# A change to a kernel

A Trainium2 kernel in raw Bass. Each change is traced through the code before it is run; then its result is given, and at the end why.

## The inputs

From the reference program:

~~~python
kernel_name = 'mk_perceiver_d1_seqx_r4_5a2f39'
~~~

The reference program's inputs, by name, type and shape:

~~~text
x: float32 [2, 256, 512]
ctx_2048: float32 [2, 4096, 512]
itok_BxS_0_1023: int32 [2, 256]
L0_xattn_W_kvc: float32 [512, 128]
L0_xattn_W_dq: float32 [512, 192]
L0_xattn_W_uq: float32 [192, 2048]
L0_xattn_W_qr: float32 [192, 1024]
L0_xattn_W_uk: float32 [128, 2048]
L0_xattn_W_kr: float32 [128, 64]
L0_xattn_W_uv: float32 [128, 2048]
L0_xattn_W_o: float32 [2048, 512]
L0_attn_Wq: float32 [512, 1024]
L0_attn_Wk: float32 [512, 512]
L0_attn_Wv: float32 [512, 512]
L0_attn_Wo: float32 [1024, 512]
L0_ffn_w_gate: float32 [1408, 512]
L0_ffn_w_up: float32 [1408, 512]
L0_ffn_w_down: float32 [512, 1408]
L0_ffn_up_reorder_index: int32 [512]
L0_ffn_down_reorder_index: int32 [1408]
~~~

## The kernel

This version passes the check below. Parts that the changes do not touch are left out, as marked.

~~~python
from contextlib import ExitStack, contextmanager
import numpy as np
import concourse.bass as bass
from concourse import mybir
F32 = mybir.dt.float32
BF16 = mybir.dt.bfloat16
I32 = mybir.dt.int32
U32 = mybir.dt.uint32
ALU = mybir.AluOpType
ACT = mybir.ActivationFunctionType
AX = mybir.AxisListType
P = 128
B, S, D = 2, 256, 512
LK = 4096
NT = B * S // P
TPB = S // P
DC = D // P
H, HD, KVC, QC, R = 16, 128, 128, 192, 64
QLO, QHI = P, QC - P
LOOKBACK = 8
WIN = LOOKBACK + 1
GQ = P // H
NG = P // GQ
# ... lines 24 to 27 left out
NH, NKV, AD = 16, 8, 64
REP = NH // NKV
# ... lines 30 to 32 left out
FI = 1408
FT = FI // NT
FCH = [(0, 128), (128, 128), (256, 96)]
NFC = NT * len(FCH)
FP8_MAX = 448.0
EPS = 1e-5
class Line:
    def __init__(self, name, sem, step):
        self.name, self.sem, self.step, self.n, self.base = name, sem, step, 0, 0
# ... lines 42 to 44 left out
class Counter:
# ... lines 46 to 50 left out
        self.eng = {"PE": nc.tensor, "ACT": nc.scalar, "DVE": nc.vector, "POOL": nc.gpsimd, "SP": nc.sync}
# ... lines 52 to 54 left out
    def line(self, name, step, software=False):
        assert not self.stack, "a line has to be made outside of the loops"
        ln = Line(name, self.es.enter_context(self.nc.semaphore("s_" + name)), step)
# ... lines 58 to 66 left out
    def done(self, line, ins, *gates):
        ln = self.lines[line]
        ins.then_inc(ln.sem, ln.step)
        ln.n += ln.step
        m = Mark(ln, ln.n, self.path)
        for g in gates:
            g.opened[-1][line] = m
        return m
    def wait(self, engs, *gates):
        for e in engs.split():
            for g in gates:
                for d in range(len(g.opened) - 1, -1, -1):
                    for m in g.opened[d].values():
                        self.wait_mark(e, m)
                    if g.opened[d]:
                        break
                    if d > 0:
                        for m in self.plan["opened"].get(self.stack[d - 1][0], {}).get(g.name, {}).values():
                            self.wait_mark(e, m, prev=True)
    def wait_mark(self, eng, mark, prev=False):
        key = (eng, mark.line.name, mark.path, prev)
        if self.seen.get(key, -1) >= mark.n:
            return
        self.seen[key] = mark.n
        ln = self.lines[mark.line.name]
        v = mark.n + ln.base
        active = {x[0]: x[1] for x in self.stack}
        expr = None
        for lp in mark.path:
            k = self.plan["K"].get(lp, {}).get(mark.line.name, 0)
            if lp in active:
                if k:
                    expr = active[lp] * k if expr is None else expr + active[lp] * k
            else:
                v += (self.iters[lp] - 1) * k
        if prev:
            v -= self.plan["K"].get(mark.path[-1], {}).get(mark.line.name, 0)
        self.eng[eng].wait_ge(ln.sem, v if expr is None else expr + v)
        if eng == "SP":
            self.hold(eng)
# ... lines 107 to 110 left out
    def loop(self, name, n):
        if self.stack:
            self.hold(*self.eng)
        start = {k: ln.n for k, ln in self.lines.items()}
        with self.nc.Fori(0, n) as i:
            self.iters[name] = n
            self.stack.append((name, i))
            self.seen = {}
            for g in self.gates:
                g.opened.append({})
            yield i
            self.new["opened"][name] = {}
            for g in self.gates:
                inner = g.opened.pop()
                if inner:
                    self.new["opened"][name][g.name] = inner
                    g.opened[-1].update(inner)
            self.stack.pop()
            self.seen = {}
        ks = {}
        for k, ln in self.lines.items():
            d = ln.n - start.get(k, ln.n)
            ks[k] = d
            ln.n += d * (n - 1)
        self.new["K"][name] = ks
# ... lines 136 to 143 left out
        self.full, self.free = Gate(c, name + " full"), Gate(c, name + " free")
    def __getitem__(self, k):
        return self.t[k]
class Ring:
    def __init__(self, bufs):
        self.bufs, self.i, self.depth = bufs, 0, None
    def take(self):
        c = self.bufs[0].c
        if self.depth != c.path:
            self.depth, self.i = c.path, 0
        b = self.bufs[self.i % len(self.bufs)]
        self.i += 1
        return b
def build(nc, a, out, plan):
    with ExitStack() as es:
        c = Counter(nc, es, plan)
        T, A, V, G, SP = nc.tensor, nc.scalar, nc.vector, nc.gpsimd, nc.sync
        def sb(name, shape, dt=F32, scope=None):
            return Buf(c, name, (scope or es).enter_context(nc.sbuf_tensor(name, shape, dt)))
        banks = Ring([Buf(c, f"ps{i}", es.enter_context(nc.psum_tensor(f"ps{i}", [P, 512], F32))) for i in range(7)])
        psO = Buf(c, "psO", es.enter_context(nc.psum_tensor("psO", [P, 512], F32)))
# ... lines 165 to 169 left out
        def load(buf, dst, src, eng="SP"):
            ln = dma_line(buf)
            h = c.eng[eng]
            with nc.allow_non_contiguous_dma(reason="strided weight or index layouts"):
                return c.done(ln, h.dma_start(dst, src), buf.full)
        wait, done = c.wait, c.done
        turn = [0]
        def evac(dst, dst_ap, bank, bank_ap, eng=None):
            if eng is None:
                eng = ("ACT", "DVE")[turn[0] % 2]
                turn[0] += 1
            wait(eng, bank.full)
            if eng == "ACT":
                ins = A.activation(dst_ap, bank_ap, ACT.Copy)
            else:
                ins = V.tensor_copy(dst_ap, bank_ap)
            return done(eng, ins, dst.full, bank.free)
        ident = sb("ident", [P, P])
# ... lines 188 to 196 left out
        def layer_norm(xin, st=st, hN=hN):
            wait("DVE", x1.full)
            wait("POOL", half.full)
# ... lines 200 to 205 left out
            done("DVE", V.tensor_scalar(st[:, 8:9], st[:, 7:8], EPS, None, ALU.add), st.full)
            wait("POOL", st.full)
            done("POOL", G.tensor_tensor(st[:, 9:10], st[:, 8:9], half[:], ALU.pow), st.full)
            wait("DVE", hN.free)
            wait("DVE", st.full)
            done("DVE", V.tensor_scalar(hN[:], xin, st[:, 6:7], st[:, 9:10], ALU.subtract, ALU.mult), hN.full, st.free, x1.free)
        def transpose_h():
# ... lines 213 to 215 left out
            wait("PE", ident.full)
# ... lines 217 to 221 left out
        def matmuls(parts, *gates):
            for o, terms in parts:
                for n, (l, rh) in enumerate(terms):
                    ins = T.matmul(o, l, rh, start=n == 0, stop=n == len(terms) - 1)
            return done("PE", ins, *gates)
        def rope(ps, heads, cs, sn, ra, rb, dst, dst_ap):
# ... lines 228 to 235 left out
            done("DVE", V.tensor_tensor(av, xv, cs.unsqueeze(1).to_broadcast([P, heads, AD]), ALU.mult), ra.full)
            for d0, s0 in ((0, hf), (hf, 0)):
                m = done("DVE", V.tensor_tensor(bv[:, :, d0:d0 + hf], xv[:, :, s0:s0 + hf],
                                              sn[:, d0:d0 + hf].unsqueeze(1).to_broadcast([P, heads, hf]), ALU.mult), rb.full, ps.free)
            wait("POOL", ra.full)
            wait("POOL", rb.full)
            done("POOL", G.tensor_tensor(dst_ap.rearrange("p (h c d) -> p h c d", h=heads, c=2),
                                       av.unsqueeze(2).to_broadcast([P, heads, 2, AD]),
                                       bv.unsqueeze(2).to_broadcast([P, heads, 2, AD]), ALU.add), dst.full, ra.free, rb.free)
        with ExitStack() as xs:
# ... lines 246 to 248 left out
            vo = xsb("vo", [P, H * D])
# ... lines 250 to 271 left out
            done("DVE", V.tensor_copy(seg[:, 0:NT], segi[:]), seg.full)
            wait("DVE", seg.full)
            done("DVE", V.tensor_copy(seg[:, NT:NT + 1], seg[:, 0:1]), seg.full)
            wait("DVE", seg.full)
            done("DVE", V.tensor_scalar(beg[:], seg[:], -float(LOOKBACK), 0.0, ALU.add, ALU.max), beg.full)
            wait("DVE", beg.full)
            done("DVE", V.tensor_scalar(beg[:], beg[:], float(LK - WIN), None, ALU.min), beg.full)
            wait("DVE", beg.full)
            done("DVE", V.tensor_tensor(upos[:], seg[:, 0:NT], beg[:, 0:NT], ALU.subtract), upos.full)
            def gather(t):
# ... lines 282 to 284 left out
                done("DVE", V.tensor_tensor(idxc[:], beg[:, bass.ds(t, 1)], bstart[:, bass.ds(t, 1)], ALU.add), idxc.full)
                done("DVE", V.tensor_copy(idxr[:], beg[:, bass.ds(t, 1)]), idxr.full)
                for buf, idx, src in ((cg, idxc, a["ctx"].rearrange("b s d -> (b s) d")), (rt, idxr, a["ktab"])):
                    ln = dma_line(buf, software=True)
                    wait("POOL", buf.free)
                    wait("POOL", idx.full)
                    c.hold("POOL")
                    done(ln, G.indirect_dma_start(buf[:], None, src, bass.IndirectOffsetOnAxis(ap=idx[:, 0:1], axis=0)),
                         buf.full, idx.free)
            gather(0)
            done("POOL", G.memset(g_hi[:], 0.0), g_hi.full)
            done("POOL", G.memset(wqr_hi[:], 0.0), wqr_hi.full)
            done("POOL", G.memset(msk[:], 0.0), msk.full)
            wait("DVE", ident.full)
# ... lines 299 to 339 stand in the diff
                        matmuls([(pg[:, 0:P], [(t[:, 0:P], t[:, QC:QC + P])]),
                                 (pg[0:QHI, P:2 * P], [(t[:, P:QC], t[:, QC:QC + P])])], pg.full, t.free)
# ... lines 342 to 355 stand in the diff
            load(x1, x1[:].rearrange("p (t d) -> p t d", t=NT), a["x"].rearrange("b (t p) d -> p (b t) d", p=P))
            load(tab, tab[:].rearrange("p (t d) -> p t d", t=NT), a["qtab"].rearrange("(t p) d -> p t d", p=P))
            load(wkvc, wkvc[:].rearrange("p (k n) -> p k n", k=DC), a["W_kvc"].rearrange("(k p) n -> p k n", p=P))
            load(wkr, wkr[:, 0:R], a["W_kr"])
            load(wkr, wkr[:, R:R + R // 2], a["W_kr"][:, R // 2:R])
            load(wkr, wkr[:, R + R // 2:2 * R], a["W_kr"][:, 0:R // 2])
            load(wqr_lo, wqr_lo[:], a["W_qr"][0:QLO, :])
            wait("SP", wqr_hi.full)
            load(wqr_hi, wqr_hi[0:QHI, :], a["W_qr"][QLO:QC, :])
            for e in ("PE", "ACT", "DVE", "POOL", "SP"):
                for o in ("PE", "ACT", "DVE"):
                    c.wait_mark(e, Mark(c.lines[o], c.lines[o].n, ()))
            load(wq, wq[:].rearrange("p (k n) -> p k n", k=DC), a["Wq"].rearrange("(k p) n -> p k n", p=P))
            qc = xsb("qc", [P, 2 * P])
            ct = Ring([xsb(f"ct{i}", [P, DC * 3 * P]) for i in range(2)])
# ... lines 371 to 373 left out
            kn = xsb("kn", [P, NG * KVC])
            pt = Ring([xsb(f"pt{i}", [P, 4 * P]) for i in range(2)])
            pr = Ring([xsb(f"pr{i}", [P, 4 * GK]) for i in range(4)])
            sm = Ring([xsb(f"sm{i}", [P, 12]) for i in range(4)])
            qa = xsb("qa", [P, P * H])
            qr = xsb("qr", [P, P * H])
# ... lines 380 to 393 stand in the diff
                xin = x1[:, bass.ds(ti * D, D)]
                wait("PE", psO.free, oc.full, vo.full)
                ov = oc[:].rearrange("p (q h) -> p h q", h=H)
                matmuls([(psO[:], [(ov[:, h, :], vo[:, h * D:(h + 1) * D]) for h in range(H)])], psO.full, oc.free)
                wait("DVE", psO.full)
                done("DVE", V.tensor_tensor(xin, psO[:], xin, ALU.add), x1.full, psO.free)
            def cross_attention(ti, last=None):
                wait("PE", cg.full)
                wait("ACT DVE", kc.free)
                def window_transposes(s):
                    cb = ct.take()
# ... lines 405 to 415 left out
                def key_latents(s, cb):
# ... lines 417 to 420 left out
                    src = ps[:, 0:3 * P].rearrange("p (j g q) -> p j g q", j=3, g=NG)
# ... lines 422 to 425 left out
                for s in range(WIN // 3):
                    ahead = window_transposes(s + 1) if s + 1 < WIN // 3 else None
# ... lines 428 to 434 left out
                done("DVE", V.tensor_scalar(mtmp[:, 0:GK], pat[:, GK:], uc, NEG, ALU.is_gt, ALU.mult), mtmp.full)
                done("DVE", V.tensor_scalar(mtmp[:, GK:], pat[:, GK:], uc, -float(LOOKBACK), ALU.subtract, ALU.is_lt), mtmp.full)
                wait("DVE", mtmp.full)
                done("DVE", V.scalar_tensor_tensor(mtmp[:, GK:], mtmp[:, GK:], NEG, mtmp[:, 0:GK], ALU.mult, ALU.add), mtmp.full)
                wait("DVE", mtmp.full)
                done("DVE", V.tensor_tensor(msk[:, 0:GK], mtmp[:, GK:], pat[:, 0:GK], ALU.add), msk.full, mtmp.free)
# ... lines 441 to 458 left out
                wait("ACT", qc.free)
                evac(qc, qc[:, 0:P], pq, pq[:, 0:P], "ACT")
                evac(qc, qc[0:QHI, P:2 * P], pq, pq[0:QHI, P:2 * P], "ACT")
                wait("PE", qc.full)
                wait("PE", wqr_lo.full)
                wait("PE", wqr_hi.full)
                wait("POOL", qn.free)
# ... lines 466 to 489 left out
                    done("DVE", V.tensor_tensor(kr[:, s * 3 * P:(s + 1) * 3 * P], ps[:, 0:3 * P],
                                              rtT[:, s * 3 * P:(s + 1) * 3 * P], ALU.mult), kr.full, ps.free, rtT.free)
# ... lines 492 to 505 left out
                def scores(n):
# ... lines 507 to 515 left out
                    pv = p[:].rearrange("p (g k) -> p g k", g=4)
# ... lines 517 to 519 left out
                    done("DVE", V.tensor_reduce(s[:, 0:4], sv, AX.X, ALU.max), s.full)
                    wait("DVE", s.full)
                    done("DVE", V.tensor_tensor(pv, sv, s[:, 0:4].unsqueeze(2).to_broadcast([P, 4, GK]), ALU.subtract), p.full, ps.free)
# ... lines 523 to 525 left out
                    done("DVE", V.tensor_reduce(s[:, 4:8], pv, AX.X, ALU.add), s.full)
                    wait("DVE", s.full)
                    done("DVE", V.reciprocal(s[:, 8:12], s[:, 4:8]), s.full)
                    wait("POOL", s.full)
                    wait("POOL", p.full)
                    done("POOL", G.tensor_tensor(pv, pv, s[:, 8:12].unsqueeze(2).to_broadcast([P, 4, GK]), ALU.mult), p.full, s.free)
                    return p
                def weights_transposed(n, p):
# ... lines 534 to 540 left out
                    evac(q, q[0:GK, :], ps, ps[0:GK, :], "ACT")
                    return q
                def values(n, q):
                    ps = banks.take()
# ... lines 545 to 547 left out
                    evac(oc, oc[:, n * 512:(n + 1) * 512], ps, ps[:], "DVE")
                def key_rows(n):
                    ps = banks.take()
                    wait("PE", ps.free)
                    for i in range(4):
                        g = 4 * n + i
# ... lines 554 to 559 stand in the diff
                    ps_.append(scores(n))
                    key_rows(n)
                if last is not None:
                    output_projection(last)
                wait("ACT DVE", oc.free)
                wait("PE", kn.full)
                q = weights_transposed(0, ps_[0])
                for n in range(4):
                    ahead = weights_transposed(n + 1, ps_[n + 1]) if n < 3 else None
                    values(n, q)
                    q = ahead
            cross_attention(0)
            with c.loop("tiles", NT - 1) as i:
                cross_attention(i + 1, i)
            output_projection(NT - 1)
        for e in ("PE", "ACT", "DVE", "POOL", "SP"):
            for o in ("PE", "ACT", "DVE", "POOL", "d_cg", "d_rt"):
                c.wait_mark(e, Mark(c.lines[o], c.lines[o].n, ()))
        qwg = sb("qwg", [P, DC * FI], BF16)
        qwu = sb("qwu", [P, DC * FI], BF16)
        qwd = sb("qwd", [P, NFC * D], BF16)
        wsg = sb("wsg", [P, FI])
        wsu = sb("wsu", [P, FI])
        wsd = sb("wsd", [P, D])
        identb = sb("identb", [P, P], BF16)
# ... lines 585 to 591 stand in the diff
            top, mul, inv, sc = (s[0:rows, i * 2:i * 2 + segs] for i in range(4))
            wait("DVE", src.full, s.free)
            done("DVE", V.tensor_reduce(top, sv, AX.X, ALU.max, apply_absolute_value=True), s.full)
            wait("DVE", s.full)
            done("DVE", V.reciprocal(inv, top), s.full)
            wait("DVE", s.full)
            done("DVE", V.tensor_scalar(mul, inv, FP8_MAX, None, ALU.mult), s.full)
            done("DVE", V.tensor_scalar(sc, top, 1.0 / FP8_MAX, None, ALU.mult), s.full)
        def quant_scale(src, src_ap, segs, y, y_ap, s, *gates):
            rows = src_ap.shape[0]
            sv = src_ap.rearrange("p (s n) -> p s n", s=segs)
            yv = y_ap.rearrange("p (s n) -> p s n", s=segs)
            mul = s[0:rows, 2:2 + segs]
            wait("ACT", src.full, s.full, y.free)
            for i in range(segs):
                done("ACT", A.activation(yv[:, i], sv[:, i], ACT.Copy, scale=mul[:, i:i + 1]), y.full, src.free, s.free, *gates)
        def quant_magic(y, y_ap, m, m_ap):
            wait("DVE", y.full, m.free)
            done("DVE", V.tensor_scalar(m_ap.bitcast(U32), y_ap.bitcast(U32), 0x7F800000, 0x00400000,
                                        ALU.bitwise_and, ALU.bitwise_or), m.full)
            wait("DVE", m.full)
            done("DVE", V.tensor_scalar(m_ap, m_ap, 1.5 * 2.0 ** -6, 2.0 ** 20, ALU.max, ALU.mult), m.full)
            wait("POOL", m.full, y.full)
            done("POOL", G.tensor_tensor(y_ap, y_ap, m_ap, ALU.add), y.full)
        def quant_out(y, y_ap, m, m_ap, dst, dst_ap):
            wait("DVE", y.full, m.full, dst.free)
            done("DVE", V.tensor_tensor(dst_ap, y_ap, m_ap, ALU.subtract), dst.full, y.free, m.free)
        def diagonal(s, scale_ap, rows, dg):
            wait("DVE", dg.free, s.full, ident.full)
            done("DVE", V.tensor_scalar(dg[0:rows, 0:rows], ident[0:rows, 0:rows], scale_ap, None, ALU.mult), dg.full, s.free)
        def spread(dg, rows, dst, dst_ap):
            ps = banks.take()
            wait("PE", ps.free, dg.full, ones.full)
            matmuls([(ps[:, 0:rows], [(ones[0:rows, :], dg[0:rows, 0:rows])])], ps.full, dg.free)
            evac(dst, dst_ap, ps, ps[:, 0:rows], "ACT")
        with ExitStack() as ss:
            ssb = lambda n, s, d=F32: sb(n, s, d, ss)
            wk, wv = ssb("wk", [P, DC * NKV * AD]), ssb("wv", [P, DC * NKV * AD])
            wao = ssb("wao", [P, 8 * D])
            sn = ssb("sn", [P, NH * 2 * AD])
            kn2 = ssb("kn2", [P, NKV * P])
            sa, sbb = ssb("sa", [P, 512]), ssb("sbb", [P, 512])
            qT = ssb("qT", [P, NH * S])
            kT = ssb("kT", [P, NKV * S])
            v1 = ssb("v1", [P, TPB * NKV * VW])
            px = Ring([ssb(f"px{i}", [P, 3 * REP * P]) for i in range(2)])
            tri = ssb("tri", [P, P])
            rden = Ring([ssb(f"rden{i}", [P, 2 * REP]) for i in range(2)])
            yn = ssb("yn", [P, TPB * NH * AD])
            yT = ssb("yT", [P, NH * AD])
            wr = [ssb(f"wr{i}", [P, FI]) for i in range(4)]
            wm = ssb("wm", [P, FI])
            wsc = [ssb(f"wsc{i}", [P, 8]) for i in range(3)]
            di = [ssb(f"di{i}", [P, 1], I32) for i in range(4)]
            wb = ssb("wb", [P, FI], BF16)
            dgs = [ssb(f"dg{i}", [P, P]) for i in range(2)]
            for buf in di:
                dma_line(buf)
            for buf in wr:
                if buf is wr[len(FCH)]:
                    c.line("d_" + buf.name, 16)
                else:
                    c.line("g_" + buf.name, 16, software=True)
            load(wk, wk[:].rearrange("p (k n) -> p k n", k=DC), a["Wk"].rearrange("(k p) n -> p k n", p=P))
            load(wv, wv[:].rearrange("p (k n) -> p k n", k=DC), a["Wv"].rearrange("(k p) n -> p k n", p=P))
# ... lines 657 to 667 stand in the diff
                o, n = FCH[s] if s < len(FCH) else (None, P)
                return ti, o, n, wr[p % 4], wm, wsc[p % 3]
            def fetch_index(b, p):
                ti, o, n, _, _, _ = piece(b, p)
                if o is not None:
                    d = di[p % 4]
                    wait("SP", d.free)
                    load(d, d[0:n, :], a["d_idx"].rearrange("(n o) -> n o", o=1)[bass.ds(ti * FT + o, n), :])
            def fetch(b, p):
                ti, o, n, w, _, _ = piece(b, p)
                if o is None:
                    wait("SP", w.free)
                    done("d_" + w.name, SP.dma_start(w[:], a["w_down"][bass.ds(ti * P, P), :]), w.full)
                    return
                d = di[p % 4]
                wait("POOL", w.free, d.full)
# ... lines 684 to 703 left out
            def piece_transpose(b, p):
                ti, o, n, _, _, s = piece(b, p)
                if o is None:
                    spread(dgs[0], P, wsd, wsd[:, bass.ds(ti * P, P)])
                    wait("PE", wb.full, identb.full)
                    for i in range(NT):
# ... lines 710 to 715 left out
                        qv = qwd[:].rearrange("p (c o) -> p c o", o=D)
                        pv = pb[:, 0:3 * P].rearrange("p (s o) -> p s o", s=3)
                        evac(qwd, qv[:, 3 * i:3 * i + 2, bass.ds(ti * P, P)], ps, pv[:, 0:2, :], "ACT")
                        evac(qwd, qv[0:FCH[2][1], 3 * i + 2, bass.ds(ti * P, P)], ps, pv[0:FCH[2][1], 2, :], "ACT")
                    return
                for i, (qw, ws) in enumerate(((qwg, wsg), (qwu, wsu))):
                    spread(dgs[i], n, ws, ws[:, bass.ds(ti * FT + o, n)])
                    ps = banks.take()
                    wait("PE", ps.free, wb.full, identb.full)
                    pb = ps[:].bitcast(BF16)
                    for k in range(DC):
                        ins = T.transpose(pb[:, k * P:k * P + n], wb[0:n, i * D + k * P:i * D + (k + 1) * P], identb[0:n, 0:n])
                    done("PE", ins, ps.full, wb.free)
                    evac(qw, qw[:].rearrange("p (k m) -> p k m", k=DC)[:, :, bass.ds(ti * FT + o, n)], ps,
                         pb[:, 0:DC * P].rearrange("p (k m) -> p k m", k=DC)[:, :, 0:n], "ACT")
            with c.loop("batches", B) as b:
                def slot(k, step=lambda: None):
                    if 0 <= k - 1 < NPC:
                        piece_scale(b, k - 1)
                    if 0 <= k - 3 < NPC:
                        piece_transpose(b, k - 3)
                    if 0 <= k - 2 < NPC:
                        piece_out(b, k - 2)
                    if k + 2 < NPC:
                        fetch(b, k + 2)
                    if 0 <= k - 1 < NPC:
                        piece_magic(b, k - 1)
                    if k < NPC:
                        piece_top(b, k)
                    step()
                    if k + 3 < NPC:
                        fetch_index(b, k + 3)
                def project(t, between):
                    ti = b * TPB + t
                    cos, sin = tab[:, bass.ds(ti * P, AD)], tab[:, bass.ds(ti * P + AD, AD)]
                    wait("PE", hT.full, wq.full)
                    wait("POOL", sn.free)
# ... lines 753 to 764 left out
                    done("DVE", V.tensor_tensor(ko[:, :, 0:AD], kv, cos.unsqueeze(1).to_broadcast([P, NKV, AD]), ALU.mult), kn2.full)
                    for d0, s0 in ((0, AD // 2), (AD // 2, 0)):
                        done("DVE", V.tensor_tensor(ko[:, :, AD + d0:AD + d0 + AD // 2], kv[:, :, s0:s0 + AD // 2],
                                                    sin[:, d0:d0 + AD // 2].unsqueeze(1).to_broadcast([P, NKV, AD // 2]), ALU.mult), kn2.full, ps.free)
# ... lines 769 to 774 left out
                    for src, dst, quads in ((kn2, kT, 2), (sn, qT, 4)):
                        wait("PE", src.full)
# ... lines 777 to 786 left out
                wait("ACT DVE", qT.free, kT.free, v1.free)
# ... lines 788 to 800 left out
                wait("PE", v1.full)
                wait("DVE", yn.free)
                def att_scores(kh):
                    q3 = qT[:, kh * REP * S:(kh + 1) * REP * S].rearrange("p (r q) -> p r q", r=REP)
                    p0 = banks.take()
                    wait("PE", p0.free)
                    matmuls([(p0[:], [(kT[:, kh * S:kh * S + P], qT[:, kh * REP * S:(kh + 1) * REP * S])])], p0.full, kT.free, qT.free)
                    p1 = banks.take()
                    wait("PE", p1.free)
                    matmuls([(p1[:, 0:REP * P], [(kT[:, kh * S + P:(kh + 1) * S], q3[:, :, P:S])])], p1.full, kT.free, qT.free)
                    x = px.take()
                    wait("ACT", x.free)
                    wait("ACT", p0.full)
                    done("ACT", A.activation(x[:, 0:REP * S], p0[:], ACT.Tanh, scale=ASCALE / SOFTCAP), x.full, p0.free)
                    wait("ACT", p1.full)
                    done("ACT", A.activation(x[:, REP * S:], p1[:, 0:REP * P], ACT.Tanh, scale=ASCALE / SOFTCAP), x.full, p1.free)
                    wait("ACT", x.full)
                    done("ACT", A.activation(x[:], x[:], ACT.Exp, scale=SOFTCAP), x.full)
                    wait("POOL", x.full)
                    wait("POOL", tri.full)
                    d0 = x[:, 0:REP * S].rearrange("p (r q) -> p r q", r=REP)[:, :, 0:P]
                    d1 = x[:, REP * S:].rearrange("p (r q) -> p r q", r=REP)
                    for d in (d0, d1):
                        done("POOL", G.tensor_tensor(d, d, tri[:].unsqueeze(1).to_broadcast([P, REP, P]), ALU.mult), x.full)
                    return x
                def att_values(kh, x):
                    y = banks.take()
                    wait("PE", y.free)
                    wait("PE", x.full)
                    va, vb = v1[:, kh * VW:(kh + 1) * VW], v1[:, (NKV + kh) * VW:(NKV + kh + 1) * VW]
                    parts = [(y[:, r * VW:(r + 1) * VW], [(x[:, r * S:r * S + P], va)]) for r in range(REP)]
                    parts += [(y[:, (REP + r) * VW:(REP + r + 1) * VW],
                               [(x[:, r * S + P:(r + 1) * S], va), (x[:, REP * S + r * P:REP * S + (r + 1) * P], vb)])
                              for r in range(REP)]
                    matmuls(parts, y.full, x.free, v1.free)
                    rd = rden.take()
                    wait("DVE", y.full)
                    wait("DVE", rd.free)
                    yv = y[:, 0:2 * REP * VW].rearrange("p (t r w) -> p t r w", t=TPB, w=VW)
                    done("DVE", V.reciprocal(rd[:], y[:, AD:AD + (2 * REP - 1) * VW + 1:VW]), rd.full)
                    wait("DVE", rd.full)
                    done("DVE", V.tensor_tensor(
                        yn[:].rearrange("p (t r w) -> p t r w", t=TPB, w=AD)[:, :, kh * REP:(kh + 1) * REP, :], yv[:, :, :, 0:AD],
                        rd[:].rearrange("p (t r) -> p t r", t=TPB).unsqueeze(3).to_broadcast([P, TPB, REP, AD]), ALU.mult), yn.full, y.free, rd.free)
                xs_ = {0: att_scores(0)}
                for kh in range(NKV):
                    def step(kh=kh):
                        if kh + 1 < NKV:
                            xs_[kh + 1] = att_scores(kh + 1)
                        att_values(kh, xs_[kh])
                    slot(TPB + kh, step)
                slot(TPB + NKV)
                assert TPB + NKV - 3 >= NPC - 1
                wait("PE", yn.full)
                wait("PE", wao.full)
                for qt in range(TPB):
                    wait("ACT DVE", yT.free)
                    for n in range(2):
                        ps = banks.take()
                        wait("PE", ps.free)
                        for i in range(4):
                            o = qt * NH * AD + (4 * n + i) * P
                            ins = T.transpose(ps[:, i * P:(i + 1) * P], yn[:, o:o + P], ident[:])
                        done("PE", ins, ps.full, yn.free)
                        evac(yT, yT[:, n * 512:(n + 1) * 512], ps, ps[:])
                    wait("PE", psO.free)
                    wait("PE", yT.full)
                    matmuls([(psO[:], [(yT[:, k * P:(k + 1) * P], wao[:, k * D:(k + 1) * D]) for k in range(8)])], psO.full, yT.free)
                    xo = x1[:, bass.ds(b * (TPB * D) + qt * D, D)]
                    wait("DVE", psO.full)
                    done("DVE", V.tensor_tensor(xo, psO[:], xo, ALU.add), x1.full, psO.free)
# ... lines 872 to 878 stand in the diff
            g=[sb(f"g{i}_{u}", [P, FT]) for i in range(NT)], t=[sb(f"t{i}_{u}", [P, FT]) for i in range(NT)],
            tops=sb(f"tops_{u}", [P, NT]), ts=sb(f"ts_{u}", [P, 4]),
            tq=[sb(f"tq{i}_{u}", [P, FT], BF16) for i in range(NT)],
            tqT=[sb(f"tqT{i}_{u}", [P, len(FCH) * P], BF16) for i in range(NT)],
            ot=sb(f"ot_{u}", [P, D])) for u in range(TU)]
# ... lines 884 to 892 stand in the diff
            hN, xq, xm, xs, xqT, ts, ot = (w[k] for k in ("hN", "xq", "xm", "xs", "xqT", "ts", "ot"))
            layer_norm(xin, w["st"], hN)
            yield
            quant_top(hN, hN[:], 1, xs)
            quant_scale(hN, hN[:], 1, hN, hN[:], xs)
            yield
            quant_magic(hN, hN[:], xm, xm[:])
            yield
            quant_out(hN, hN[:], xm, xm[:], xq, xq[:])
            ps = banks.take()
# ... lines 903 to 911 left out
            def gate_up(i):
# ... lines 913 to 921 left out
                done("DVE", V.scalar_tensor_tensor(t[:], pu[:, 0:FT], xs[:, 6:7], wsu[:, o:o + FT], ALU.mult, ALU.mult),
                     t.full, pu.free, xs.free)
                wait("POOL", g.full, wsg.full)
                done("POOL", G.tensor_tensor(g[:], g[:], wsg[:, o:o + FT], ALU.mult), g.full)
# ... lines 926 to 930 left out
                done("DVE", V.tensor_tensor(t[:], t[:], g[:], ALU.mult), t.full, g.free)
                wait("DVE", t.full)
                done("DVE", V.tensor_reduce(tops[:, i:i + 1], t[:], AX.X, ALU.max, apply_absolute_value=True), tops.full)
# ... lines 934 to 942 left out
            wait("DVE", tops.full, ts.free)
            done("DVE", V.tensor_reduce(ts[:, 0:1], tops[:], AX.X, ALU.max), ts.full, tops.free)
            wait("DVE", ts.full)
            done("DVE", V.reciprocal(ts[:, 3:4], ts[:, 0:1]), ts.full)
            wait("DVE", ts.full)
            done("DVE", V.tensor_scalar(ts[:, 1:2], ts[:, 3:4], FP8_MAX, None, ALU.mult), ts.full)
            done("DVE", V.tensor_scalar(ts[:, 2:3], ts[:, 0:1], 1.0 / FP8_MAX, None, ALU.mult), ts.full)
            for t in w["t"]:
                wait("ACT", ts.full, t.full)
                done("ACT", A.activation(t[:], t[:], ACT.Copy, scale=ts[:, 1:2]), t.full, ts.free)
            yield
            for g, t in zip(w["g"], w["t"]):
                quant_magic(t, t[:], g, g[:])
            yield
            wait("PE", identb.full)
            for g, t, tq, tqT in zip(w["g"], w["t"], w["tq"], w["tqT"]):
                quant_out(t, t[:], g, g[:], tq, tq[:])
                ps = banks.take()
                wait("PE", ps.free, tq.full)
                pb = ps[:].bitcast(BF16)
                for s, (o, n) in enumerate(FCH):
                    ins = T.transpose(pb[0:n, s * P:(s + 1) * P], tq[:, o:o + n], identb[:])
                done("PE", ins, ps.full, tq.free)
                wait("ACT", tqT.free)
                evac(tqT, tqT[:, 0:2 * P], ps, pb[:, 0:2 * P], "ACT")
                evac(tqT, tqT[0:FCH[2][1], 2 * P:3 * P], ps, pb[0:FCH[2][1], 2 * P:3 * P], "ACT")
            down = banks.take()
            wait("PE", down.free, qwd.full, *(x.full for x in w["tqT"]))
            matmuls([(down[:], [(w["tqT"][k // 3][:, k % 3 * P:(k % 3 + 1) * P], qwd[:, k * D:(k + 1) * D])
                               for k in range(NFC)])], down.full, *(x.free for x in w["tqT"]))
            yield
            wait("DVE", down.full, ts.full, wsd.full, ot.free)
            done("DVE", V.scalar_tensor_tensor(ot[:], down[:], ts[:, 2:3], wsd[:], ALU.mult, ALU.mult), ot.full, down.free, ts.free)
            wait("DVE", ot.full)
            done("DVE", V.tensor_tensor(ot[:], ot[:], xin, ALU.add), ot.full)
            wait("SP", ot.full)
            done("d_" + ot.name, SP.dma_start(out.rearrange("b s d -> (b s) d")[bass.ds(ti * P, P), :], ot[:]), ot.free)
        with c.loop("ffn", NT // TU) as step:
            running = [ffn(step * TU + u, tiles[u]) for u in range(TU)]
            while running:
                running = [f for f in running if next(f, "end") != "end"]
        for tile in tiles:
            ln = c.lines["d_" + tile["ot"].name]
            c.wait_mark("SP", Mark(ln, ln.n, ()))
        return c.new
def constants():
    f = np.float32
    half = R // 2
    inv = (1.0 / 10000.0 ** (np.arange(half, dtype=np.float64) / half)).astype(f)
# ... lines 992 to 1030 left out
~~~

## The check

Each version is built for the chip and then run in the instruction-level simulator with its race detector on. The run must end, and the outputs must be finite and agree with the reference within bounds. A version can fail by a data race, a semaphore race, a deadlock, NaN or inf, wrong values, a read of memory that it has not written, or a refusal by the build. The simulator fills memory that was never written with NaN and refuses most reads of bytes that still belong to an earlier tile.

## Change 1, to the kernel above

~~~diff
--- before.py
+++ after.py
@@ -299,41 +299,40 @@
             done("DVE", V.tensor_copy(eg[:].rearrange("p (q h) -> p q h", h=H),
                                     ident[:].unsqueeze(2).to_broadcast([P, P, H])), eg.full)
             with ExitStack() as hs:
-                HU = 4
-                sets = [dict(uq_lo=sb(f"uq_lo{s}", [P, HD], F32, hs), uq_hi=sb(f"uq_hi{s}", [QHI, HD], F32, hs),
-                             uk=sb(f"uk{s}", [KVC, HD], F32, hs), uv=sb(f"uv{s}", [KVC, HD], F32, hs),
-                             wo=sb(f"wo{s}", [HD, D], F32, hs)) for s in range(HU)]
+                HG, HU = 4, 8
+                sets = [dict(uq_lo=sb(f"uq_lo{s}", [P, HG * HD], F32, hs), uq_hi=sb(f"uq_hi{s}", [QHI, HG * HD], F32, hs),
+                             uk=sb(f"uk{s}", [KVC, HG * HD], F32, hs), uv=sb(f"uv{s}", [KVC, HG * HD], F32, hs),
+                             wo=sb(f"wo{s}", [HD, HG * D], F32, hs)) for s in range(HU // HG)]
                 tw = Ring([sb(f"tw{i}", [P, 2 * P + QC], F32, hs) for i in range(2)])
                 wait("DVE", g_hi.full)
                 for w in sets:
                     for buf in w.values():
                         dma_line(buf)
-                with c.loop("heads", H // HU) as hi:
-                    for s in range(HU):
-                        w = sets[s]
-                        col = hi * (HU * HD) + s * HD
-                        for k, src in (("uq_lo", a["W_uq"][0:QLO, bass.ds(col, HD)]),
-                                       ("uq_hi", a["W_uq"][QLO:QC, bass.ds(col, HD)]),
-                                       ("uk", a["W_uk"][:, bass.ds(col, HD)]),
-                                       ("uv", a["W_uv"][:, bass.ds(col, HD)]),
-                                       ("wo", a["W_o"][bass.ds(col, HD), :])):
+                with c.loop("heads", H // HU) as step:
+                    for s, w in enumerate(sets):
+                        col = step * (HU * HD) + s * HG * HD
+                        for k, src in (("uq_lo", a["W_uq"][0:QLO, bass.ds(col, HG * HD)]),
+                                       ("uq_hi", a["W_uq"][QLO:QC, bass.ds(col, HG * HD)]),
+                                       ("uk", a["W_uk"][:, bass.ds(col, HG * HD)]),
+                                       ("uv", a["W_uv"][:, bass.ds(col, HG * HD)]),
+                                       ("wo", a["W_o"][bass.ds(col, HG * HD), :].rearrange("(h p) d -> p h d", p=HD))):
                             wait("SP", w[k].free)
-                            load(w[k], w[k][:], src)
-                    def transposes(s):
-                        w = sets[s]
+                            load(w[k], w[k][:].rearrange("p (h d) -> p h d", h=HG) if k == "wo" else w[k][:], src)
+                    def transposes(h):
+                        w, e = sets[h // HG], h % HG * HD
                         ps = banks.take()
                         wait("PE", ps.free)
                         for k, o, n in (("uq_lo", 0, P), ("uq_hi", P, QHI), ("uk", QC, P), ("uv", QC + P, P)):
                             wait("PE", w[k].full)
                             c.hold("PE")
-                            done("PE", T.transpose(ps[:, o:o + n], w[k][:], ident[0:n, 0:n]), ps.full, w[k].free)
+                            done("PE", T.transpose(ps[:, o:o + n], w[k][:, e:e + HD], ident[0:n, 0:n]), ps.full, w[k].free)
                         t = tw.take()
                         wait("ACT", t.free)
                         evac(t, t[:], ps, ps[:, 0:2 * P + QC], "ACT")
                         return t
-                    def fold(s, t):
-                        w = sets[s]
-                        col = hi * (HU * HD) + s * HD
+                    def fold(h, t):
+                        w, e = sets[h // HG], h % HG * D
+                        col = step * (HU * HD) + h * HD
                         wait("PE", t.full)
                         pg = banks.take()
                         wait("PE", pg.free)
@@ -342,14 +341,13 @@
                         evac(g_lo, g_lo[:, bass.ds(col, P)], pg, pg[:, 0:P], "DVE")
                         evac(g_hi, g_hi[0:QHI, bass.ds(col, P)], pg, pg[0:QHI, P:2 * P], "DVE")
                         pv = banks.take()
-                        wait("PE", pv.free)
-                        wait("PE", w["wo"].full)
-                        matmuls([(pv[:], [(t[:, QC + P:QC + 2 * P], w["wo"][:])])], pv.full, t.free, w["wo"].free)
-                        evac(vo, vo[:, bass.ds(hi * (HU * D) + s * D, D)], pv, pv[:], "DVE")
+                        wait("PE", pv.free, w["wo"].full)
+                        matmuls([(pv[:], [(t[:, QC + P:QC + 2 * P], w["wo"][:, e:e + D])])], pv.full, t.free, w["wo"].free)
+                        evac(vo, vo[:, bass.ds(step * (HU * D) + h * D, D)], pv, pv[:], "DVE")
                     t = transposes(0)
-                    for s in range(HU):
-                        ahead = transposes(s + 1) if s + 1 < HU else None
-                        fold(s, t)
+                    for h in range(HU):
+                        ahead = transposes(h + 1) if h + 1 < HU else None
+                        fold(h, t)
                         t = ahead
             load(pat, pat[:], a["pat"])
             load(wdq, wdq[:].rearrange("p (k n) -> p k n", k=DC), a["W_dq"].rearrange("(k p) n -> p k n", p=P))
@@ -380,14 +378,12 @@
             qn = xsb("qn", [P, H * 2 * R])
             oc = xsb("oc", [P, P * H])
             ra, rb = xsb("ra", [P, 512]), xsb("rb", [P, 512])
-            done("POOL", G.memset(qc[:], 0.0), qc.full)
+            done("DVE", V.memset(qc[QHI:, P:], 0.0), qc.full)
             done("POOL", G.memset(kn[:], 0.0), kn.full)
             for b_ in pt.bufs:
                 done("POOL", G.memset(b_[:], 0.0), b_.full)
             for b_ in (kc, kr):
                 zeroed = done("POOL", G.memset(b_[:, NG * GK:], 0.0), b_.full)
-            for e in ("PE", "ACT", "DVE"):
-                c.wait_mark(e, zeroed)
             def by_hq(buf, h0, n):
                 return buf[:].rearrange("p (q h) -> p h q", h=H)[:, h0:h0 + n, :]
             def output_projection(ti):
@@ -554,6 +550,9 @@
                         ins = T.transpose(ps[0:GK, i * P:(i + 1) * P], kc[:, g * GK:(g + 1) * GK], ident[:])
                     done("PE", ins, ps.full, kc.free)
                     evac(kn, kn[0:GK, n * 512:(n + 1) * 512], ps, ps[0:GK, :])
+                if last is None:
+                    for e in ("PE", "ACT", "DVE"):
+                        c.wait_mark(e, zeroed)
                 wait("ACT DVE", kn.free)
                 ps_ = []
                 for n in range(4):
@@ -585,7 +584,7 @@
         ones = sb("ones", [P, P])
         done("DVE", V.tensor_copy(identb[:], ident[:]), identb.full)
         done("POOL", G.memset(ones[:], 1.0), ones.full)
-        zeroed = done("DVE", V.memset(qwd[FCH[2][1]:, :], 0.0), qwd.full)
+        done("DVE", V.memset(qwd[:].rearrange("p (i s o) -> p i s o", s=3, o=D)[FCH[2][1]:, :, 2, :], 0.0), qwd.full)
         def quant_top(src, src_ap, segs, s):
             rows = src_ap.shape[0]
             sv = src_ap.rearrange("p (s n) -> p s n", s=segs)
@@ -657,11 +656,10 @@
             load(wao, wao[:].rearrange("p (k n) -> p k n", k=8), a["Wo"].rearrange("(k p) n -> p k n", p=P))
             load(tri, tri[:], a["tri"])
             v1v = v1[:].rearrange("p (x w) -> p x w", w=VW)
-            done("DVE", V.memset(v1v[:, :, AD:AD + 1], 1.0), v1.full)
-            vz = done("DVE", V.memset(v1v[:, :, AD + 1:], 0.0), v1.full)
-            for e in ("PE", "ACT", "DVE"):
+            done("POOL", G.memset(v1v[:, :, AD:AD + 1], 1.0), v1.full)
+            vz = done("POOL", G.memset(v1v[:, :, AD + 1:], 0.0), v1.full)
+            for e in ("PE",):
                 c.wait_mark(e, vz)
-                c.wait_mark(e, zeroed)
             NPC = TPB * (len(FCH) + 1)
             def piece(b, p):
                 ti, s = b * TPB + p // (len(FCH) + 1), p % (len(FCH) + 1)
@@ -872,7 +870,7 @@
         for e in ("PE", "ACT", "DVE", "POOL", "SP"):
             for o in ("PE", "ACT", "DVE", "POOL"):
                 c.wait_mark(e, Mark(c.lines[o], c.lines[o].n, ()))
-        TU = 2
+        TU = 4
         tiles = [dict(
             st=sb(f"st_{u}", [P, 12]), hN=sb(f"hN_{u}", [P, D]), xq=sb(f"xq_{u}", [P, D], BF16),
             xm=sb(f"xm_{u}", [P, D]), xs=sb(f"xs_{u}", [P, 8]), xqT=sb(f"xqT_{u}", [P, D], BF16),
@@ -884,9 +882,8 @@
         for tile in tiles:
             c.line("d_" + tile["ot"].name, 16)
             for b_ in tile["tqT"]:
-                zeroed = done("POOL", G.memset(b_[:], 0.0), b_.full)
-        for e in ("ACT", "DVE"):
-            c.wait_mark(e, zeroed)
+                zeroed = done("DVE", V.memset(b_[FCH[2][1]:, 2 * P:], 0.0), b_.full)
+        c.wait_mark("PE", zeroed)
         wait("DVE", x1.full)
         def ffn(ti, w):
             xin = x1[:, bass.ds(ti * D, D)]
~~~

### Trace

1. Hunks in order.
   - Heads fold: `HG, HU = 4, 8`; two weight sets of four heads each, loop trips 4 to 2, wider loads, `wo` loaded through a 3-D view.
   - Setup: `qc` is zeroed by DVE only at `qc[QHI:, P:]`; the waits on `zeroed` leave setup.
   - `cross_attention`: those waits reappear under `if last is None`, before `kn.free`.
   - `qwd`: the memset narrows to rows 96.. of chunk 2.
   - `v1`: memsets move to POOL, and only PE waits on them.
   - FFN: `TU = 4`; `tqT` memset narrows and moves to DVE; only PE waits.

2. Heads, indices. `H // HU` is 2.
   - At step 0, h=0: set 0, e=0, col=0. At h=5: set 1, e=128 in `transposes`, e=512 in `fold`, col=640. At step 1, h=7: col=1024+896=1920, which is head 15.
   - `wo` holds W_o row col+h*128+p at [p, h*512+d], and `fold` reads `w["wo"][:, e:e+D]`, the matching head.
   - `vo` receives step*4096+h*512, so 16 heads fill 8192 columns.
   - `uq_hi` has 64 rows and uses `ident[0:64,0:64]`. Operands and destinations agree.

3. Heads, reuse and space. Could the second trip load over weights still being read?
   - `wait("SP", w[k].free)` takes the previous trip's last PE mark, because `done` keeps the latest mark per line. For set 0 that is h=3, its last reader.
   - A set costs 4*(4*512+2048)=16 KiB, so two cost 32 KiB against 16 before. The scope that follows (`ct`, `kn`, `qa`, `qr`, `qn`, `oc` and others) needs over 60 KiB from the same released region, so the growth fits.

4. `qc`. ACT writes `qc[:, 0:P]` and `qc[0:QHI, P:2*P]`; DVE zeroes partitions 64..127 of the second half. The regions are disjoint and complete. `wait("PE", qc.full)` in the first call sees both the ACT and the DVE mark at depth 0. The five-engine wait before the allocation orders DVE behind the old readers in `hs`.

5. Moved `zeroed` wait. Does anything touch the POOL-zeroed bytes earlier?
   - `kr` writes end at column 9*128=1152=NG*GK (with GK=72), so the tail is untouched. `kn` and `pt` are written after the new wait. The closure reads `zeroed` during `cross_attention(0)`, before its rebinding.
   - One further write loses the cover of the setup wait: `done("POOL", G.memset(msk[:], 0.0), msk.full)` precedes the DVE write `msk[:, 0:GK]`. The old setup wait ordered them. `g_hi.full` covers only an earlier memset, and the lines just before the mask are left out. A possible race, undecided by the print.

6. `qwd` and `v1`.
   - `qwd` has 12 blocks of 512. Chunks 0 and 1 get all partitions from the evacuations, and chunk 2 gets rows 0..95; the memset fills 96..127. PE's `qwd.full` in the FFN finds both lines at depth 0.
   - `v1` POOL memsets touch columns AD and beyond in SBUF, legal for that engine. `c.wait_mark(e, vz)` protects the only reader whose wait is visible; the evacuations of `v1` are left out.

7. `TU = 4`, space. One tile set is 25,456 bytes, four are 101,824. The closed `ss` scope held roughly 127 KiB, so this fits. The two extra output semaphores are outweighed by ten fewer weight lines. `tqT` rows 96..127 of the last 128 columns are zeroed, and evacuations fill the rest; PE waits on the last DVE mark.

8. `TU = 4`, PSUM. The generators run in lockstep: each tile's code up to a `yield` is emitted before the next tile's. One stage takes four transpose banks, then `down = banks.take()`, and yields before DVE reads `down`. Is seven banks enough?
   - Counting takes relative to the stage start: tile 0 transposes 0..3, down 4; tile 1: 5..8, down 9; tile 2: 10..13, down 14; tile 3: 15..18, down 19.
   - Modulo 7, down 0 sits in slot 4. Takes 11 and 18 are also slot 4. Down 1 sits in slot 2, and take 16 is slot 2. Downs 2 and 3 (slots 0 and 5) are not taken again.
   - At `TU = 2` takes end at 9, so down 0 was never re-taken. That explains the passing code.

9. Does `wait("PE", ps.free, tq.full)` stop take 11? The free mark of down 0 comes from the final `scalar_tensor_tensor`, which is emitted only after the yield of all four tiles. At take 11 the gate holds an older free mark, already met by take 4. PE therefore transposes tile 2's data into the bank holding down 0. PSUM writes from TensorE land in issue order according to the Trainium skill's PSUM page, so this overwrite follows the down matmul. Take 18 overwrites it once more.

10. What does DVE then read? `wait("DVE", down.full, ...)` uses the bank's gate, whose PE entry now names take 18, since `g.opened[-1][line] = m` replaces the earlier mark. DVE is thus ordered after the overwrite.
    - The transposes fill 3*128 bf16 values, 768 bytes, or fp32 columns 0..191 of down 0 (chunk 2 only on 96 partitions). Down 1 suffers the same from take 16.
    - Quantised bf16 pairs read as fp32 are finite but unrelated to the down projection. They are scaled by `ts` and `wsd`, added to `xin` and stored for tiles 0 and 1.

11. Is it also a race? Write against read is ordered by the replaced mark. ACT's evacuation of take 18 and DVE's read of down 0 are released by the same PE mark on one bank. The PSUM page counts read against read as a collision, so a bank conflict may be reported, if the detector covers two reads.

12. Ranking. The overwritten `down` banks are certain on every schedule, because PE's program order fixes them. The read-read bank overlap and the `msk` ordering are possible detector reports. The forecast is finite wrong values in the first two FFN tiles, with a race report as the main alternative.

Verdict before the run: it gives wrong values (chance of passing: 4 in 100).

### Result

The version failed with a data race.

~~~text
PsumBankConflict: PSUM bank conflict (core 0): DVE READ(ps5) and the earlier Activation READ(ps5) both use PSUM bank 5, partitions 0-31, and nothing orders them: the earlier instruction is Activation instruction #380 and engine DVE is only synchronized with Activation instructions through #372.
Prior Instruction I-5239 : ACT Activation out=[dt.bfloat16@tqT3_3_set+256:[[384, 96], [1, 128]]] in=[dt.bfloat16@ps5_set+256:[[1024, 96], [1, 128]], 0, 1, 0] func=ActivationFunctionType.Copy  update:S[s_ACT]++1
Current Instruction I-5259 : DVE TensorScalarPtr wait:S[s_d_ot_0]>=16 out=[dt.float32@ot_0_set:[[512, 128], [1, 512]]] in=[dt.float32@ps5_set:[[512, 128], [1, 512]], dt.float32@ts_0_set+2:[[4, 128], [1, 1]], dt.float32@wsd_set:[[512, 128], [1, 512]]] op0=AluOpType.mult reverse0=False op1=AluOpType.mult reverse1=False apply_transpose=False is_tensor_scalar_addr=False is_scalar_tensor_tensor=True is_tensor_tensor_scan=False negate_second_output=False  update:S[s_DVE]++1
~~~

## Trying a fix

Step 11 found this, resting on steps 8 to 10: DVE's READ(ps5) into `ot_0` is down 0; Activation's READ(ps5) into `tqT3_3` (#380) evacuates take 18. The PE mark orders DVE only through #372. A `yield` before `down = banks.take()` keeps all transposes ahead of the downs.

~~~diff
--- before.py
+++ after.py
@@ -964,4 +964,5 @@
                 evac(tqT, tqT[:, 0:2 * P], ps, pb[:, 0:2 * P], "ACT")
                 evac(tqT, tqT[0:FCH[2][1], 2 * P:3 * P], ps, pb[0:FCH[2][1], 2 * P:3 * P], "ACT")
+            yield
             down = banks.take()
             wait("PE", down.free, qwd.full, *(x.full for x in w["tqT"]))
~~~

With the added yield, takes 0..15 are all transposes, evacuated where they are emitted, and the four downs are takes 16..19, slots 2 to 5 of seven. None is taken again before its DVE read. SBUF and the number of takes stay the same. The remaining risk is a value error or conflict hidden behind the first report, in the last stage or in left-out lines; the earlier memset changes ran without a report. Chance of passing: 90 in 100.

The patched version passed the check.

The pass confirms that emitting all sixteen transpose takes before the four `down` takes removes the reported conflict; the patched version was not run on a chip. It cures the fault: no `down` bank is taken again before DVE reads it, and `TU = 4` stays. It gives up running one tile's down matmul among later tiles' transposes. The `msk` order that step 5 doubts drew no report but was not tested alone.

## Why change 1 failed

The rule comes from the message, and the PSUM page gives the chip's ground for it: two engines may not use one bank and quadrant at the same time, reads against reads included, so their uses have to be ordered. Before the change no wait protected a held `down`; the small number of takes in the stage did.

A chip would be harmed too (not run): PE overwrites the unread result in issue order, and the two reads raise a hardware error if they overlap in time.

The trace in hindsight. Steps 8 to 10 found the cause, and their counts hold. Step 11 wrote that a conflict "may be reported, if the detector covers two reads", and step 12 listed it among "possible detector reports" below the wrong values. That ranking was wrong.

Two reads were taken for doubtful ground, although the PSUM page counts them and the check runs with its race detector on. Step 11 also had the decisive fact: one PE mark releases both ACT and DVE, and no printed wait of DVE covers tile 3's evacuations. That lack of order is as fixed as the overwrite. It is met during the run, whereas wrong values show only in the finished outputs.

The `msk` doubt of step 5 was not the reported fault. The patched version leaves that memset and that mask write as they were and passes, so the check reports no race there; the left-out lines that may order them are not shown.

To carry over. When a change raises how many tiles run in lockstep, count every take of a shared bank ring between a result's write and its emitted read. If the bank comes round again first and no wait protects the held result, the result is overwritten before it is read, whatever order the reads have. Check also which engines use the bank unordered, since that conflict is reported before any value is compared.
